# A change to a kernel

A Trainium2 kernel in Tile for eight cores. Each change is traced through the code before it is run; then its result is given, and at the end why.

## The inputs

From the reference program:

~~~python
kernel_name = 'mk_prb_d1_jaxref_r8_cccf64'
~~~

The reference program's inputs, by name, type and shape, before any split over the cores:

~~~text
L0_attn_h: bfloat16 [4, 512, 256]
L0_attn_w_q_a: bfloat16 [256, 192]
L0_attn_g_q_a: bfloat16 [192]
L0_attn_w_q_b: bfloat16 [192, 3072]
L0_attn_w_kv_a: bfloat16 [256, 128]
L0_attn_g_kv_a: bfloat16 [64]
L0_attn_w_kv_b: bfloat16 [64, 4096]
L0_attn_w_o: bfloat16 [2048, 256]
L0_ffn_router_w: bfloat16 [64, 256]
L0_ffn_w_gate: bfloat16 [64, 256, 96]
L0_ffn_w_up: bfloat16 [64, 256, 96]
L0_ffn_w_down: bfloat16 [64, 96, 256]
~~~

## The kernel

This version passes the check below.

~~~python
import numpy as np
import ml_dtypes
from concourse import mybir
import concourse.bass as bass
BF = mybir.dt.bfloat16
F32 = mybir.dt.float32
ALU = mybir.AluOpType
AF = mybir.ActivationFunctionType
AX = mybir.AxisListType
G8 = [list(range(8))]
ALL = ("core_a", "core_b", "hbm")
SCALE = 1.0 / float(np.sqrt(192.0))
def input_shard_spec():
    return {
        "L0_attn_h": (("core_a", "core_b"), None, None),
        "L0_attn_w_q_b": (None, ALL),
        "L0_attn_w_kv_b": (None, ALL),
        "L0_attn_w_o": (ALL, None),
        "L0_ffn_w_gate": (ALL, None, None),
        "L0_ffn_w_up": (ALL, None, None),
        "L0_ffn_w_down": (ALL, None, None),
    }
def _tables():
    bf = ml_dtypes.bfloat16
    p = np.arange(128)
    ident = np.eye(128)
    ones = np.ones((128, 128))
    strict = (p[:, None] < p[None, :]).astype(np.float64)
    iota1 = np.broadcast_to((np.arange(64) + 1)[None, :, None], (128, 64, 2)).reshape(128, 128)
    scan = np.broadcast_to((np.arange(8) > 0)[None, None, :], (128, 8, 8)).reshape(128, 64)
    e2 = np.concatenate([np.eye(64), np.eye(64)], 0)
    dsel = np.zeros((128, 4, 8))
    for c in range(4):
        dsel[0::2, c, 2 * c] = 1
        dsel[1::2, c, 2 * c + 1] = 1
    inv = 1.0 / 10000.0 ** (np.arange(0, 64, 2) / 64.0)
    def cs(pos):
        f = pos[..., None] * inv
        c = np.concatenate([np.cos(f), np.cos(f)], -1)
        s = np.concatenate([-np.sin(f), np.sin(f)], -1)
        return c, s
    kc, ks = cs((np.arange(4)[None, :] * 128 + p[:, None]).astype(np.float64))
    stat = np.concatenate(
        [ident, strict, iota1, scan, e2, dsel.reshape(128, 32), kc[..., 0:32].reshape(128, 128), ks.reshape(128, 256)], 1
    )
    dyn = []
    for h in range(2):
        pos = (np.arange(2)[:, None] * 256 + 2 * p[None, :] + h).reshape(256).astype(np.float64)
        c, s = cs(pos)
        r = np.arange(64)
        neg = np.where(p[None, :] > 2 * r[:, None] + h, -1e30, 0.0)
        dyn.append(np.concatenate([np.concatenate([c.T, c.T], 0), np.concatenate([s.T, s.T], 0), np.concatenate([neg, neg], 0)], 1))
    return stat.astype(bf), np.stack(dyn, 1).astype(bf)
ORDER = "mm" + "amam" + "aa" + "ma" + "am" + "am" + "amamamammam" + "mamammamm"
def kernel(tc, ins, outs):
    nc = tc.nc
    from contextlib import ExitStack
    ET = mybir.EngineType
    with ExitStack() as es:
        es.enter_context(tc.manual_schedule(engines={ET.PE, ET.Activation, ET.DVE}))
        _Kernel(tc, ins, outs, es).run()
class _Kernel:
    def __init__(self, tc, ins, outs, es):
        self.tc, self.nc, self.ins, self.out, self.es = tc, tc.nc, ins, outs[0], es
        stat_np, dyn_np = _tables()
        self.stat_d = self.nc.inline_tensor(stat_np, name="cst_stat")
        self.dyn_d = self.nc.inline_tensor(dyn_np, name="cst_dyn")
        self.nstat = stat_np.shape[1]
        self.pool = es.enter_context(tc.sbuf_pool(name="sb", bufs=1))
        self.dpool = es.enter_context(tc.sbuf_pool(name="dp", bufs=1))
        self.t1p = es.enter_context(tc.sbuf_pool(name="t1p", bufs=2))
        self.ppool = es.enter_context(tc.sbuf_pool(name="pt", bufs=6))
        self.wk = es.enter_context(tc.psum_pool(name="wk", bufs=2))
        self.sp = es.enter_context(tc.psum_pool(name="sp", bufs=3))
        self.op = es.enter_context(tc.psum_pool(name="op", bufs=1))
    def W(self, dt=F32):
        return self.wk.tile([128, 512 if dt == F32 else 1024], dt, name="w", tag="w")
    def S(self, dt=F32):
        return self.sp.tile([128, 512 if dt == F32 else 1024], dt, name="s", tag="s")
    def O(self, i, dt=F32):
        return self.op.tile([128, 512 if dt == F32 else 1024], dt, name=f"o{i}", tag=f"o{i}")
    def T(self, shape, dt=BF, name=None):
        return self.pool.tile(shape, dt, name=name)
    def gather(self, dst, src, stream):
        with self.tc.collective(replica_groups=G8, shared_outs=[dst], sems=1, stream=stream) as cc:
            (s0,) = cc.sems
            n = cc.remote_dma_broadcast_einops(dst, src, remote_sem=s0, repeat="R p f -> S p R f")
            cc.wait_inc(s0, n, acquire=[dst])
    def a2a(self, dst, src, stream):
        with self.tc.collective(replica_groups=G8, shared_outs=[dst], sems=1, stream=stream) as cc:
            (s0,) = cc.sems
            n = cc.remote_dma_broadcast_einops(dst, src, remote_sem=s0, rearrange="R p S f -> S p R f")
            cc.wait_inc(s0, n, acquire=[dst])
    def run(self):
        self.front()
        a = self.attention()
        m = self.moe()
        for who in ORDER:
            next({"a": a, "m": m}[who], None)
        for _ in m:
            pass
        for _ in a:
            pass
    def warm(self, n):
        for _ in range(n):
            self.nc.tensor.matmul(self.dm[:], self.ones[:], self.warmr[:], start=True, stop=True)
    def front(self):
        nc, T, ins = self.nc, self.T, self.ins
        x = ins["L0_attn_h"]
        wqb = ins["L0_attn_w_q_b"]
        pev = wqb[:, :].rearrange("r (i d) -> r i d", i=2)
        cst = T([128, self.nstat], BF, "cst")
        xb = T([128, 4, 256], BF, "xb")
        self.xo = xo = T([128, 2, 256], BF, "xo")
        wq0 = T([128, 384], BF, "wq0")
        wq1 = T([64, 384], BF, "wq1")
        wkv = T([64, 512], BF, "wkv")
        wo = T([128, 2, 256], BF, "wo")
        pay = T([128, 384], BF, "pay")
        rt = T([64, 256], BF, "rt")
        wqa = T([128, 2, 192], BF, "wqa")
        wkva = T([128, 2, 128], BF, "wkva")
        gq = T([128, 192], BF, "gq")
        gk = T([128, 64], BF, "gk")
        dyn = T([128, 640], BF, "dyn")
        self.wg = wg = T([128, 4, 4, 96], BF, "wg")
        self.wu = wu = T([128, 4, 4, 96], BF, "wu")
        self.wd = wd = T([96, 8, 256], BF, "wd")
        hs = nc.scalar.partition_id() % 2
        nc.sync.dma_start(out=cst[:, 0:128], in_=self.stat_d[:, 0:128])
        nc.scalar.dma_start(
            out=xo[:].unsqueeze(2),
            in_=x[0, :, :].rearrange("(j p h) f -> p j h f", j=2, h=2)[:, :, bass.ds(hs, 1), :],
        )
        nc.sync.dma_start(out=rt[:], in_=ins["L0_ffn_router_w"][:, :])
        nc.sync.dma_start(out=wq0[:], in_=wqb[0:128, :])
        nc.sync.dma_start(out=wq1[:], in_=wqb[128:192, :])
        nc.sync.dma_start(out=wkv[:], in_=ins["L0_attn_w_kv_b"][:, :])
        nc.sync.dma_start(out=xb[:], in_=x[0, :, :].rearrange("(t p) f -> p t f", p=128))
        nc.sync.dma_start(out=wqa[:], in_=ins["L0_attn_w_q_a"][:, :].rearrange("(c p) o -> p c o", c=2))
        nc.sync.dma_start(out=pay[:, 128:256].rearrange("p (i d) -> p i d", i=2), in_=pev[0:128, :, 128:192])
        nc.sync.dma_start(out=pay[64:128, 256:384].rearrange("p (i d) -> p i d", i=2), in_=pev[128:192, :, 128:192])
        nc.sync.dma_start(out=wkva[:], in_=ins["L0_attn_w_kv_a"][:, :].rearrange("(c p) o -> p c o", c=2))
        nc.sync.dma_start(out=cst[:, 128:], in_=self.stat_d[:, 128:])
        nc.sync.dma_start(out=gq[:], in_=ins["L0_attn_g_q_a"][:].unsqueeze(0).to_broadcast([128, 192]))
        nc.sync.dma_start(out=gk[:], in_=ins["L0_attn_g_kv_a"][:].unsqueeze(0).to_broadcast([128, 64]))
        nc.sync.dma_start(out=wo[:], in_=ins["L0_attn_w_o"][:, :].rearrange("(i p) o -> p i o", i=2))
        o = 0
        def cut(n):
            nonlocal o
            o += n
            return cst[:, o - n : o]
        ident, strict, iota1, scan, e2, dsel, kcos, ksin = (cut(n) for n in (128, 128, 128, 64, 64, 32, 128, 256))
        self.ident, self.strict, self.iota1, self.scan, self.e2, self.dsel = ident, strict, iota1, scan, e2, dsel
        self.qcos, self.qsin, self.neg = dyn[:, 0:256], dyn[:, 256:512], dyn[:, 512:640]
        self.warmr = T([128, 512], BF, "warmr")
        self.ones = ones = T([128, 128], BF, "ones")
        nc.vector.memset(ones[:], 1.0)
        nc.vector.memset(self.warmr[:], 1.0)
        nh = T([128, 8], F32, "nh")
        nc.gpsimd.memset(nh[:], -0.5)
        self.kk = kk = T([128, 4, 130], BF, "kk")
        nc.gpsimd.memset(kk[:, :, 128:129], 1.0)
        self.hm = T([96, 2, 4, 64, 2], BF, "hm")
        self.zs = T([128, 8, 8], BF, "zs")
        self.part = T([128, 2, 8, 256], BF, "part")
        nc.gpsimd.memset(self.zs[:], 0.0)
        nc.gpsimd.memset(self.hm[:], 0.0)
        for j in range(2):
            nc.gpsimd.memset(self.part[:, j, 4:8, :], 0.0)
        self.dm = self.O(2)
        self.warm(4)
        st = T([128, 6, 6], F32, "st")
        mv = T([128, 6, 2], F32, "mv")
        nm = T([128, 6], F32, "nm")
        ve = T([128, 6], F32, "ve")
        rs = T([128, 6], F32, "rs")
        nmr = T([128, 2], F32, "nmr")
        xc = T([128, 6, 256], BF, "xc")
        ve6 = T([128, 6], F32, "ve6")
        rr = T([128, 6], F32, "rr")
        m6 = T([128, 6], F32, "m6")
        ms = T([128, 8], F32, "ms")
        sq = T([128, 192], BF, "sq")
        pr = self.O(0, BF)
        for c in range(2):
            nc.tensor.transpose(pr[:, c * 64 : c * 64 + 64], rt[:, c * 128 : c * 128 + 128], ident[0:64, 0:64])
        wrT = T([128, 2, 64], BF, "wrT")
        nc.scalar.copy(wrT[:], pr[:, 0:128].rearrange("p (c n) -> p c n", c=2))
        pto = self.S(BF)
        for j in range(2):
            for c in range(2):
                nc.tensor.transpose(pto[:, c * 256 + j * 128 : c * 256 + j * 128 + 128], xo[:, j, c * 128 : c * 128 + 128], ident)
        xoT = T([128, 2, 256], BF, "xoT")
        nc.scalar.copy(xoT[:], pto[:, 0:512].rearrange("p (c n) -> p c n", c=2))
        for j in range(2):
            nc.vector.bn_stats(st[:, j, :], xo[:, j, :])
        for j in range(2):
            nc.vector.bn_aggr(mv[:, j, :], st[:, j, :])
        nc.vector.tensor_scalar_add(ve[:, 0:2], mv[:, 0:2, 1], 1e-5)
        nc.gpsimd.tensor_tensor(rs[:, 0:2], ve[:, 0:2], nh[:, 0:2], op=ALU.pow)
        nc.vector.tensor_scalar_mul(nm[:, 0:2], mv[:, 0:2, 0], -1.0)
        for j in range(2):
            nc.vector.tensor_scalar(xc[:, j, :], xo[:, j, :], mv[:, j, 0:1], None, op0=ALU.subtract)
        nc.vector.tensor_scalar_mul(ve6[:, 0:2], ve[:, 0:2], 1e-6)
        plg = self.O(1)
        for c in range(2):
            nc.tensor.matmul(plg[:, 256:320], ones[:], wrT[:, c, :], start=(c == 0), stop=(c == 1))
        pt = self.W(BF)
        for i in range(2):
            nc.tensor.transpose(pt[:, i * 192 : i * 192 + 128], wq0[:, i * 192 : i * 192 + 128], ident)
            nc.tensor.transpose(pt[:, i * 192 + 128 : i * 192 + 192], wq1[:, i * 192 : i * 192 + 128], ident[0:64, 0:64])
        wsb = T([128, 64], F32, "wsb")
        nc.vector.tensor_copy(wsb[:], plg[:, 256:320])
        for j in range(2):
            for c in range(2):
                nc.tensor.matmul(plg[:, j * 64 : j * 64 + 64], xoT[:, c, j * 128 : j * 128 + 128], wrT[:, c, :], start=(c == 0), stop=(c == 1))
        ptc = self.S(BF)
        for j in range(2):
            for c in range(2):
                nc.tensor.transpose(ptc[:, c * 256 + j * 128 : c * 256 + j * 128 + 128], xc[:, j, c * 128 : c * 128 + 128], ident)
        for i in range(2):
            nc.tensor.transpose(pt[:, 384 + i * 64 : 448 + i * 64], wkv[:, i * 256 : i * 256 + 128], ident[0:64, 0:64])
            nc.tensor.transpose(pt[:, 512 + i * 64 : 576 + i * 64], wkv[:, i * 256 + 128 : i * 256 + 256], ident[0:64, 0:64])
        wT = T([128, 640], BF, "wT")
        self.xns = xns = T([128, 2, 4, 64], BF, "xns")
        lg = T([128, 2, 64], F32, "lg")
        mx = T([128, 2, 8], F32, "mx")
        Ms = T([128, 8, 2, 8], BF, "Ms")
        nb = T([128, 2], F32, "nb")
        ex = T([128, 2, 64], F32, "ex")
        em = T([128, 2, 64], F32, "em")
        Z = T([128, 2], F32, "Z")
        s8 = T([128, 2], F32, "s8")
        den = T([128, 2], F32, "den")
        rden = T([128, 2], F32, "rden")
        Ws = T([128, 8, 2, 8], BF, "Ws")
        qn = T([128, 2, 256], BF, "qn")
        nc.scalar.copy(wT[:], pt[:, 0:640])
        for j in range(2):
            nc.vector.scalar_tensor_tensor(lg[:, j, :], wsb[:], nm[:, j : j + 1], plg[:, j * 64 : j * 64 + 64], op0=ALU.mult, op1=ALU.add)
        nc.vector.tensor_tensor(nmr[:], nm[:, 0:2], rs[:, 0:2], op=ALU.mult)
        for j in range(2):
            nc.scalar.activation(xns[:, j], xo[:, j, :].rearrange("p (q c) -> p c q", c=4), AF.Identity, bias=nmr[:, j : j + 1], scale=rs[:, j : j + 1])
        for j in range(2):
            nc.vector.max(mx[:, j, :], lg[:, j, :])
        for j in range(2):
            nc.vector.tensor_scalar(Ms[:, :, j, :], lg[:, j, :].rearrange("p (s e) -> p s e", s=8), mx[:, j, 7:8], None, op0=ALU.is_ge)
        self.Mr = Mr = T([128, 8, 16], BF, "Mr")
        self.a2a(Mr[:], Ms[:].rearrange("p s j e -> p s (j e)"), "c")
        self.xall = xall = T([128, 8, 512], BF, "xall")
        self.gather(xall[:], xns[:].rearrange("p j c q -> p (j c q)"), "a")
        xcoT = T([128, 2, 256], BF, "xcoT")
        nc.vector.tensor_copy(xcoT[:], ptc[:, 0:512].rearrange("p (c n) -> p c n", c=2))
        nc.vector.scalar_tensor_tensor(nb[:], mx[:, :, 0], -1.0, rs[:, 0:2], op0=ALU.mult, op1=ALU.mult)
        for j in range(2):
            nc.scalar.activation(ex[:, j, :], lg[:, j, :], AF.Exp, bias=nb[:, j : j + 1], scale=rs[:, j : j + 1], accum_out=Z[:, j : j + 1])
        self.warm(1)
        pm = self.W()
        for i in range(2):
            wuk = wT[:, 384 + i * 64 : 448 + i * 64]
            nc.tensor.matmul(pm[:, i * 64 : i * 64 + 64], wT[:, i * 192 : i * 192 + 128], wuk, start=True, stop=True)
            nc.tensor.matmul(pm[0:64, 128 + i * 64 : 192 + i * 64], wT[:, i * 192 + 128 : i * 192 + 192], wuk, start=True, stop=True)
        nc.vector.tensor_copy(pay[:, 0:128], pm[:, 0:128])
        nc.vector.tensor_copy(pay[0:64, 256:384], pm[0:64, 128:256])
        self.wall = wall = T([128, 8, 384], BF, "wall")
        self.wvo = wvo = T([128, 8, 256], BF, "wvo")
        self.gather(wall[:], pay[:], "b")
        for hf in range(2):
            pa = slice(64 * hf, 64 * hf + 64)
            es_ = slice(4 * hf, 4 * hf + 4)
            for w_, nme in ((wg, "L0_ffn_w_gate"), (wu, "L0_ffn_w_up")):
                nc.gpsimd.tensor_copy(w_[64 * hf : 64 * hf + 1, 0, 0, 0:1], pay[64 * hf : 64 * hf + 1, 0:1])
                nc.sync.dma_start(out=w_[pa].rearrange("p e c f -> p e (c f)"), in_=ins[nme][es_, :, :].rearrange("e (p c) f -> p e (c f)", c=4))
        nc.gpsimd.tensor_copy(wd[0:1, 0, 0:1], pay[0:1, 256:257])
        nc.sync.dma_start(out=wd[:], in_=ins["L0_ffn_w_down"][:, :, :].rearrange("e f o -> f e o"))
        nc.scalar.dma_start(out=dyn[:].unsqueeze(1), in_=self.dyn_d[:, bass.ds(hs, 1), :])
        pq = self.S()
        for j in range(2):
            for c in range(2):
                nc.tensor.matmul(pq[:, j * 192 : j * 192 + 192], xcoT[:, c, j * 128 : j * 128 + 128], wqa[:, c, :], start=(c == 0), stop=(c == 1))
        for j in range(2):
            nc.scalar.activation(sq[:], pq[:, j * 192 : j * 192 + 192], AF.Square, accum_out=ms[:, j : j + 1])
        pm2 = self.O(0)
        for i in range(2):
            nc.tensor.matmul(pm2[i * 64 : i * 64 + 64, 0:256], wT[:, 512 + i * 64 : 576 + i * 64], wo[:, i, :], start=True, stop=True)
        self.warm(3)
        for t in range(2, 6):
            nc.vector.bn_stats(st[:, t, :], xb[:, t - 2, :])
        for t in range(2, 6):
            nc.vector.bn_aggr(mv[:, t, :], st[:, t, :])
        nc.vector.tensor_scalar_mul(nm[:, 2:6], mv[:, 2:6, 0], -1.0)
        nc.vector.tensor_scalar_add(ve[:, 2:6], mv[:, 2:6, 1], 1e-5)
        nc.gpsimd.tensor_tensor(rs[:, 2:6], ve[:, 2:6], nh[:, 2:6], op=ALU.pow)
        nc.vector.scalar_tensor_tensor(m6[:, 0:2], ms[:, 0:2], 1.0 / 192, ve6[:, 0:2], op0=ALU.mult, op1=ALU.add)
        nc.gpsimd.tensor_tensor(rr[:, 0:2], m6[:, 0:2], nh[:, 0:2], op=ALU.pow)
        nc.vector.tensor_scalar_mul(ve6[:, 2:6], ve[:, 2:6], 1e-6)
        for j in range(2):
            nc.vector.scalar_tensor_tensor(
                em[:, j, :].rearrange("p (s e) -> p s e", s=8),
                ex[:, j, :].rearrange("p (s e) -> p s e", s=8),
                1.0,
                Ms[:, :, j, :],
                op0=ALU.mult,
                op1=ALU.mult,
                accum_out=s8[:, j : j + 1],
            )
        nc.vector.scalar_tensor_tensor(den[:], Z[:], 1e-20, s8[:], op0=ALU.mult, op1=ALU.add)
        self.slots_a()
        nc.vector.reciprocal(rden[:], den[:])
        for j in range(2):
            nc.vector.tensor_scalar(Ws[:, :, j, :], em[:, j, :].rearrange("p (s e) -> p s e", s=8), rden[:, j : j + 1], None, op0=ALU.mult)
        self.Wr = Wr = T([128, 8, 16], BF, "Wr")
        self.a2a(Wr[:], Ws[:].rearrange("p s j e -> p s (j e)"), "c")
        for j in range(2):
            nc.vector.scalar_tensor_tensor(qn[:, j, 0:192], pq[:, j * 192 : j * 192 + 192], rr[:, j : j + 1], gq[:], op0=ALU.mult, op1=ALU.mult)
        nc.vector.tensor_copy(qn[:, :, 192:256], qn[:, :, 128:192])
        self.slots_b()
        self.warm(1)
        self.slots_c()
        self.build_D(0, 4)
        ptb = self.W(BF)
        xcT = T([128, 2, 512], BF, "xcT")
        for t in range(2, 6):
            nc.scalar.activation(xc[:, t, :], xb[:, t - 2, :], AF.Identity, bias=nm[:, t : t + 1])
        for t in range(4):
            for c in range(2):
                nc.tensor.transpose(ptb[:, c * 512 + t * 128 : c * 512 + t * 128 + 128], xc[:, 2 + t, c * 128 : c * 128 + 128], ident)
            if t < 3:
                self.warm(1)
        pqt = self.S(BF)
        for j in range(2):
            for c in range(2):
                nc.tensor.transpose(pqt[:, c * 256 + j * 128 : c * 256 + j * 128 + 128], qn[:, j, c * 128 : c * 128 + 128], ident)
        self.qT = qT = T([128, 2, 256], BF, "qT")
        self.warm(3)
        for c in range(2):
            nc.scalar.copy(xcT[:, c], ptb[:, c * 512 : c * 512 + 512])
        pkv = self.O(1)
        for t in range(4):
            for c in range(2):
                nc.tensor.matmul(pkv[:, t * 128 : t * 128 + 128], xcT[:, c, t * 128 : t * 128 + 128], wkva[:, c, :], start=(c == 0), stop=(c == 1))
        pkv3 = pkv[:].rearrange("p (t d) -> p t d", t=4)
        for t in range(4):
            nc.scalar.activation(sq[:, 0:64], pkv3[:, t, 0:64], AF.Square, accum_out=ms[:, 2 + t : 3 + t])
        kp = T([128, 4, 64], F32, "kp")
        k1 = T([128, 4, 64], F32, "k1")
        k2 = T([128, 4, 64], F32, "k2")
        for t in range(4):
            nc.scalar.activation(kp[:, t, :], pkv3[:, t, 64:128], AF.Copy, scale=rs[:, 2 + t : 3 + t])
        nc.scalar.copy(qT[:], pqt[:, 0:512].rearrange("p (c n) -> p c n", c=2))
        pvo = T([128, 256], BF, "pvo")
        nc.scalar.copy(pvo[:], pm2[:, 0:256])
        self.gather(wvo[:], pvo[:], "b")
        nc.vector.scalar_tensor_tensor(m6[:, 2:6], ms[:, 2:6], 1.0 / 64, ve6[:, 2:6], op0=ALU.mult, op1=ALU.add)
        nc.gpsimd.tensor_tensor(rr[:, 2:6], m6[:, 2:6], nh[:, 2:6], op=ALU.pow)
        self.build_D(4, 8)
        kc3 = kcos.rearrange("p (t d) -> p t d", t=4).unsqueeze(2).to_broadcast([128, 4, 2, 32])
        ks3 = ksin.rearrange("p (t d) -> p t d", t=4)
        nc.vector.tensor_tensor(k1[:].rearrange("p t (a d) -> p t a d", a=2), kp[:].rearrange("p t (a d) -> p t a d", a=2), kc3, op=ALU.mult)
        nc.vector.tensor_tensor(k2[:, :, 0:32], kp[:, :, 32:64], ks3[:, :, 0:32], op=ALU.mult)
        nc.vector.tensor_tensor(k2[:, :, 32:64], kp[:, :, 0:32], ks3[:, :, 32:64], op=ALU.mult)
        for t in range(4):
            nc.vector.scalar_tensor_tensor(kk[:, t, 64:128], pkv3[:, t, 0:64], rr[:, 2 + t : 3 + t], gk[:], op0=ALU.mult, op1=ALU.mult)
        nc.vector.tensor_tensor(kk[:, :, 0:64], k1[:], k2[:], op=ALU.add)
        self.kT = T([128, 2, 512], BF, "kT")
    def keys_T(self):
        nc, kk, kT = self.nc, self.kk, self.kT
        pkt = self.S(BF)
        for a in (1, 0):
            for t in range(4):
                for hf in range(2):
                    nc.tensor.transpose(pkt[64 * hf : 64 * hf + 64, a * 512 + t * 128 : a * 512 + t * 128 + 128], kk[:, t, a * 64 : a * 64 + 64], self.ident)
        nc.scalar.copy(kT[:], pkt[:].rearrange("p (a n) -> p a n", a=2))
    def slots_a(self):
        nc, T, Mr = self.nc, self.T, self.Mr
        M5 = Mr[:].rearrange("p (b h) (j e) -> p b h j e", h=2, j=2)
        S2 = T([128, 4, 2, 8], BF, "S2")
        pre = T([128, 64], BF, "pre")
        nc.vector.tensor_tensor(S2[:], M5[:, :, 0], M5[:, :, 1], op=ALU.add)
        nc.vector.tensor_copy(self.zs[:, :, 1:8], S2[:].rearrange("p b j e -> p e (b j)")[:, :, 0:7])
        nc.vector.tensor_tensor_scan(pre[:], self.scan, self.zs[:].rearrange("p e k -> p (e k)"), 0.0, op0=ALU.mult, op1=ALU.add)
        self.S2, self.pre = S2, pre
    def slots_b(self):
        nc, S2, pre = self.nc, self.S2, self.pre
        self.pc = pc = self.W()
        nc.tensor.matmul(pc[:, 0:64], self.strict, S2[:].rearrange("p b j e -> p (b j e)"), start=True, stop=False)
        nc.tensor.matmul(pc[:, 0:64], self.ones[:], pre[:].rearrange("p (e k) -> p k e", e=8), start=False, stop=True)
    def slots_c(self):
        nc, T, Mr = self.nc, self.T, self.Mr
        cnt = T([128, 4, 2, 16], F32, "cnt")
        Pp = T([128, 4, 2, 16], BF, "Pp")
        M4 = Mr[:].rearrange("p (b h) f -> p b h f", h=2)
        pc3 = self.pc[:, 0:64].rearrange("p (b f) -> p b f", b=4)
        nc.vector.tensor_copy(cnt[:, :, 0, :], pc3)
        nc.vector.tensor_tensor(cnt[:, :, 1, :], pc3, M4[:, :, 0], op=ALU.add)
        nc.vector.scalar_tensor_tensor(
            Pp[:].rearrange("p b h f -> p (b h f)"),
            cnt[:].rearrange("p b h f -> p (b h f)"),
            1.0,
            Mr[:].rearrange("p r f -> p (r f)"),
            op0=ALU.add,
            op1=ALU.mult,
        )
        self.Pv = Pp[:].rearrange("p b h (j e) -> p (b h) j e", j=2)
        self.D = {}
        self.tiles = [(2 * b + h, j) for b in range(2) for j in range(2) for h in range(2)]
    def build_D(self, a, b):
        io3 = self.iota1.rearrange("p (s e) -> p s e", e=2).unsqueeze(1).to_broadcast([128, 4, 64, 2])
        for r, j in self.tiles[a:b]:
            d = self.dpool.tile([128, 4, 64, 2], BF, name=f"D{r}_{j}")
            pv = self.Pv[:, r, j, :].rearrange("p (c e) -> p c e", e=2).unsqueeze(2).to_broadcast([128, 4, 64, 2])
            self.nc.vector.tensor_tensor(d[:], io3, pv, op=ALU.is_equal)
            self.D[r, j] = d
    def moe(self):
        nc, T, D, tiles = self.nc, self.T, self.D, self.tiles
        nt = len(tiles)
        pg = [self.W(), self.W()]
        for n_, (r, j) in enumerate(tiles):
            for c in range(4):
                for hf in range(2):
                    nc.tensor.matmul(
                        pg[c // 2][64 * hf : 64 * hf + 64, (c % 2) * 256 : (c % 2) * 256 + 256],
                        self.xall[:, r, j * 256 + c * 64 : j * 256 + c * 64 + 64],
                        D[r, j][:].rearrange("p c s e -> p (c s e)")[:, hf * 256 : hf * 256 + 256],
                        start=(n_ == 0 and c % 2 == 0),
                        stop=(n_ == nt - 1),
                        skip_group_check=True,
                    )
            if n_ % 2:
                yield
        xbT = T([128, 4, 256], BF, "xbT")
        for h in range(2):
            nc.vector.tensor_copy(xbT[:, 2 * h : 2 * h + 2, :], pg[h][:].rearrange("p (c n) -> p c n", c=2))
        pw = self.W()
        for c in range(4):
            for n_, (r, j) in enumerate(tiles):
                nc.tensor.matmul(
                    pw[:, c * 8 : c * 8 + 8],
                    D[r, j][:, c].rearrange("p s e -> p (s e)"),
                    self.Wr[:, r, j * 8 : j * 8 + 8],
                    start=(n_ == 0),
                    stop=(n_ == nt - 1),
                )
        ws0 = T([128, 32], F32, "ws0")
        wsl = T([128, 4], F32, "wsl")
        nc.vector.tensor_tensor(ws0[:], pw[:, 0:32], self.dsel, op=ALU.mult)
        nc.vector.reduce_sum(wsl[:], ws0[:].rearrange("p (c e) -> p c e", c=4), axis=AX.X)
        yield
        xbv = xbT[:].rearrange("p k (c s e) -> p k c e s", c=2, e=2)
        pgu = [self.W(), self.W()]
        for e in range(4):
            for k, w_ in enumerate((self.wg, self.wu)):
                for c in range(4):
                    for hf in range(2):
                        pa = slice(64 * hf, 64 * hf + 64)
                        nc.tensor.matmul(
                            pgu[hf][0:96, k * 256 + e * 64 : k * 256 + e * 64 + 64],
                            w_[pa, e, c, :],
                            xbv[pa, c, e // 2, e % 2, :],
                            start=(c == 0),
                            stop=(c == 3),
                        )
            if e == 1:
                yield
        th = T([96, 2, 256], F32, "th")
        ga = T([96, 2, 256], F32, "ga")
        hm = self.hm
        for hf in range(2):
            nc.scalar.activation(th[:, hf, :], pgu[hf][0:96, 0:256], AF.Tanh, scale=0.5)
        for hf in range(2):
            nc.vector.scalar_tensor_tensor(ga[:, hf, :], th[:, hf, :], 1.0, pgu[hf][0:96, 0:256], op0=ALU.add, op1=ALU.mult)
            gav = ga[:, hf, :].rearrange("p (c e s) -> p c e s", c=2, e=2)
            puv = pgu[hf][0:96, 256:512].rearrange("p (c e s) -> p c e s", c=2, e=2)
            for el in range(2):
                nc.vector.scalar_tensor_tensor(hm[:, el, 2 * hf : 2 * hf + 2, :, el], gav[:, :, el], 0.5, puv[:, :, el], op0=ALU.mult, op1=ALU.mult)
        yield
        DT = T([128, 4, nt, 128], BF, "DT")
        def dt(c):
            pd = self.W(BF)
            for q, (r, j) in enumerate(tiles):
                nc.tensor.transpose(pd[:, q * 128 : q * 128 + 128], D[r, j][:, c].rearrange("p s e -> p (s e)"), self.ident)
            nc.vector.tensor_copy(DT[:, c].rearrange("p q n -> p (q n)"), pd[:])
        dt(0)
        yield
        dt(1)
        yield
        yb = T([128, 4, 256], BF, "yb")
        for c2 in range(2):
            py = self.W()
            for c1 in range(2):
                for i in range(2):
                    c = 2 * c2 + c1
                    nc.tensor.matmul(py[:, c1 * 256 : c1 * 256 + 256], hm[:, i, c].rearrange("p s e -> p (s e)"), self.wd[:, 2 * c + i, :], start=(i == 0), stop=(i == 1))
            for c1 in range(2):
                c = 2 * c2 + c1
                if c1:
                    nc.scalar.activation(yb[:, c, :], py[:, c1 * 256 : c1 * 256 + 256], AF.Copy, scale=wsl[:, c : c + 1])
                else:
                    nc.vector.tensor_scalar(yb[:, c, :], py[:, c1 * 256 : c1 * 256 + 256], wsl[:, c : c + 1], None, op0=ALU.mult)
        yield
        dt(2)
        yield
        dt(3)
        yield
        self.res = T([128, 2, 256], F32, "res")
        moe = T([128, 2, 256], BF, "moe")
        for j in (1, 0):
            for r2 in range(2):
                pp = self.W()
                for r1 in range(2):
                    r = 2 * r2 + r1
                    for c in range(4):
                        nc.tensor.matmul(pp[:, r1 * 256 : r1 * 256 + 256], DT[:, c, tiles.index((r, j)), :], yb[:, c, :], start=(c == 0), stop=(c == 3))
                nc.vector.tensor_copy(self.part[:, j, 2 * r2 : 2 * r2 + 2, :].rearrange("p r f -> p (r f)"), pp[:])
                yield
            with self.tc.collective(replica_groups=G8, shared_outs=[moe[:, j, :]], shared_ins=[self.part[:, j]], sems=1, stream="ca"[j]) as cc:
                (s0,) = cc.sems
                n = cc.remote_dma_broadcast_einops(moe[:, j, :], self.part[:, j], remote_sem=s0, reduce="R p S f -> S p f", op=ALU.add)
                cc.wait_inc(s0, n, acquire=[moe[:, j, :]], acquire_for_writing=[self.part[:, j]])
            nc.gpsimd.tensor_tensor(self.res[:, j, :], moe[:, j, :], self.xo[:, j, :], op=ALU.add)
            yield
    def queries(self):
        nc, T, wall, qT, t1p = self.nc, self.T, self.wall, self.qT, self.t1p
        self.psw = psw = T([128, 8, 2, 2, 64], BF, "psw")
        for s, src, cp in ((0, wall[:, :, 128:256], nc.vector.tensor_copy), (1, wall[:, :, 256:384], nc.scalar.copy)):
            lo = 64 * s
            v = src[lo:128].rearrange("p r (i t f) -> p r i t f", i=2, t=2)
            dst = psw[lo:128, :, s].rearrange("p r i (t f) -> p r i t f", t=2)
            for t in range(2):
                cp(dst[:, :, :, t, :], v[:, :, :, 1 - t, :])
        self.X = X = T([128, 8, 256], BF, "X")
        self.Y = Y = T([128, 8, 256], BF, "Y")
        qc2 = self.qcos.unsqueeze(1).to_broadcast([128, 2, 256])
        qs2 = self.qsin.unsqueeze(1).to_broadcast([128, 2, 256])
        for g in range(4):
            P1, PA, P2 = (self.O(0), self.O(1), self.O(2)) if g % 2 == 0 else (self.S(), self.S(), self.S())
            for i in range(2):
                r = 2 * g + i
                cs_ = slice(i * 256, i * 256 + 256)
                nc.tensor.matmul(P1[:, cs_], wall[:, r, 128:256], qT[:, 0, :], start=True, stop=False)
                nc.tensor.matmul(PA[:, cs_], wall[:, r, 0:128], qT[:, 0, :], start=True, stop=False)
                nc.tensor.matmul(P1[:, cs_], wall[64:128, r, 256:384], qT[64:128, 1, :], start=False, stop=True)
                nc.tensor.matmul(PA[:, cs_], wall[0:64, r, 256:384], qT[0:64, 1, :], start=False, stop=True)
            for i in range(2):
                r = 2 * g + i
                cs_ = slice(i * 256, i * 256 + 256)
                nc.tensor.matmul(P2[:, cs_], psw[:, r, 0].rearrange("p i f -> p (i f)"), qT[:, 0, :], start=True, stop=False)
                nc.tensor.matmul(P2[:, cs_], psw[64:128, r, 1].rearrange("p i f -> p (i f)"), qT[64:128, 1, :], start=False, stop=True)
            if g == 0:
                self.keys_T()
            t1 = t1p.tile([128, 2, 256], BF, name="t1")
            t2 = t1p.tile([128, 2, 256], BF, name="t2")
            Xg = X[:, 2 * g : 2 * g + 2, :]
            nc.vector.tensor_tensor(t1[:], P1[:].rearrange("p (i n) -> p i n", i=2), qc2, op=ALU.mult)
            nc.scalar.copy(Y[:, 2 * g : 2 * g + 2, :], PA[:].rearrange("p (i n) -> p i n", i=2))
            if g < 2:
                nc.vector.tensor_tensor(t2[:], P2[:].rearrange("p (i n) -> p i n", i=2), qs2, op=ALU.mult)
            else:
                tb = t1p.tile([128, 2, 256], BF, name="tb")
                nc.scalar.copy(tb[:], P2[:].rearrange("p (i n) -> p i n", i=2))
                nc.vector.tensor_tensor(t2[:], tb[:], qs2, op=ALU.mult)
            nc.vector.tensor_tensor(Xg, t1[:], t2[:], op=ALU.add)
            yield
    def attention(self):
        nc, T, X, kT, kk = self.nc, self.T, None, self.kT, self.kk
        yield from self.queries()
        X, Y = self.X, self.Y
        fin = T([128, 2, 256], BF, "fin")
        every = T([128, 2, 8, 256], BF, "every")
        neg, e2 = self.neg, self.e2
        def home(hd):
            return (hd // 8, hd % 8) if hd % 8 < 7 else (2, hd // 8)
        pend = None
        for j in (1, 0):
            O = [self.O(i) for i in range(3)]
            fresh = [True] * 3
            units = [(0, 128, None), (1, 128, None), (2, 128, 0), (3, 64, 0)] if j else [(0, 128, 0), (1, 64, 0)]
            rl = T([128, 16], F32, f"rl{j}")
            on = T([128, 16, 64], BF, f"on{j}")
            oT = T([128, 8, 128], BF, f"oT{j}")
            def pv(un, kt, nq, ck, Ps):
                for hf in range(2):
                    for a in range(4):
                        bk, sl = home(2 * (ck * 4 + a) + hf)
                        dst = O[bk][:, sl * 65 : sl * 65 + 65]
                        nc.tensor.matmul(
                            dst if nq == 128 else dst[64:128],
                            Ps[hf][:, a * nq : a * nq + nq],
                            kk[:, kt, 64:129],
                            start=fresh[bk],
                            stop=un == len(units) - 1,
                            skip_group_check=True,
                        )
                        fresh[bk] = False
                if un < len(units) - 1:
                    return
                for bk, n, sl, h0 in ((ck, 7, 0, 8 * ck), (2, 1, ck, 8 * ck + 7)):
                    ov = O[bk][:, sl * 65 : (sl + n) * 65].rearrange("p (a d) -> p a d", d=65)
                    nc.vector.reciprocal(rl[:, h0 : h0 + n], ov[:, :, 64])
                    nc.vector.tensor_tensor(on[:, h0 : h0 + n, :], ov[:, :, 0:64], rl[:, h0 : h0 + n].unsqueeze(2).to_broadcast([128, n, 64]), op=ALU.mult)
            def outp(ck):
                pot = self.W(BF)
                for r in range(4):
                    nc.tensor.transpose(pot[:, r * 128 : r * 128 + 128], on[:, 8 * ck + 2 * r : 8 * ck + 2 * r + 2, :].rearrange("p a d -> p (a d)"), self.ident)
                nc.vector.tensor_copy(oT[:, 4 * ck : 4 * ck + 4].rearrange("p r n -> p (r n)"), pot[:, 0:512])
            last = None
            for ck in range(2):
                pr_ = slice(ck * 4, ck * 4 + 4)
                for un, (kt, nq, dg) in enumerate(units):
                    ps = [self.S(), self.S()]
                    q0 = j * 128 + (128 - nq)
                    svs = [ps[hf][:, 0 : 4 * nq].rearrange("p (a n) -> p a n", a=4) for hf in range(2)]
                    pas = [slice(64 * hf, 64 * hf + 64) for hf in range(2)]
                    ksl = slice(kt * 128, kt * 128 + 128)
                    for hf in range(2):
                        nc.tensor.matmul(svs[hf], kT[pas[hf], 0, ksl], X[pas[hf], pr_, q0 : q0 + nq], start=True, stop=False)
                    if dg is not None:
                        for hf in range(2):
                            nc.tensor.matmul(svs[hf][:, :, 0:64], neg[pas[hf], :], e2[pas[hf], :].unsqueeze(1).to_broadcast([64, 4, 64]), start=False, stop=False)
                    for hf in range(2):
                        nc.tensor.matmul(svs[hf], kT[pas[hf], 1, ksl], Y[pas[hf], pr_, q0 : q0 + nq], start=False, stop=True)
                    Ps = []
                    for hf in range(2):
                        P = self.ppool.tile([128, 512], BF, name="P")
                        nc.scalar.activation(P[:, 0 : 4 * nq], ps[hf][:, 0 : 4 * nq], AF.Exp, scale=SCALE)
                        Ps.append(P)
                    if pend is not None:
                        pend()
                    pend = lambda a=(un, kt, nq, ck, Ps), f=pv: f(*a)
                    yield
                    if last is not None and un == 1:
                        last()
                        last = None
                last = lambda ck=ck, f=outp: f(ck)
            pend()
            pend = None
            last()
            yield
            pf = self.W()
            for r in range(8):
                nc.tensor.matmul(pf[:, 0:256], oT[:, r, :], self.wvo[:, r, :], start=(r == 0), stop=(r == 7))
            yield
            nc.vector.tensor_tensor(fin[:, j, :], pf[:, 0:256], self.res[:, j, :], op=ALU.add)
            self.gather(every[:, j], fin[:, j, :], "b")
            ov = self.out[:, :, :].rearrange("b (j p h) f -> j p b h f", j=2, h=2)
            nc.sync.dma_start(out=ov[j], in_=every[:, j].rearrange("p (b h) f -> p b h f", h=2))
~~~

## The check

Each version is built for the chip and then run in the instruction-level simulator with its race detector on. The run must end, and the outputs must be finite and agree with the reference within bounds. A version can fail by a data race, a semaphore race, a deadlock, NaN or inf, wrong values, a read of memory that it has not written, or a refusal by the build. The simulator fills memory that was never written with NaN and refuses most reads of bytes that still belong to an earlier tile. Tile gives a tile its slot at its first write; tiles of one tag take their slots in the order in which the code first writes them, while other ready work may be reordered; a deadlock over slots is found when the kernel is built.

## Change 1, to the kernel above

~~~diff
--- before.py
+++ after.py
@@ -51,7 +51,7 @@
         neg = np.where(p[None, :] > 2 * r[:, None] + h, -1e30, 0.0)
         dyn.append(np.concatenate([np.concatenate([c.T, c.T], 0), np.concatenate([s.T, s.T], 0), np.concatenate([neg, neg], 0)], 1))
     return stat.astype(bf), np.stack(dyn, 1).astype(bf)
-ORDER = "mm" + "amam" + "aa" + "ma" + "am" + "am" + "amamamammam" + "mamammamm"
+ORDER = "a" + "mm" + "amam" + "a" + "ma" + "am" + "am" + "amamamammam" + "mamammamm"
 def kernel(tc, ins, outs):
     nc = tc.nc
     from contextlib import ExitStack
@@ -169,7 +169,7 @@
         for j in range(2):
             nc.gpsimd.memset(self.part[:, j, 4:8, :], 0.0)
         self.dm = self.O(2)
-        self.warm(4)
+        self.warm(8)
         st = T([128, 6, 6], F32, "st")
         mv = T([128, 6, 2], F32, "mv")
         nm = T([128, 6], F32, "nm")
@@ -210,6 +210,7 @@
         for i in range(2):
             nc.tensor.transpose(pt[:, i * 192 : i * 192 + 128], wq0[:, i * 192 : i * 192 + 128], ident)
             nc.tensor.transpose(pt[:, i * 192 + 128 : i * 192 + 192], wq1[:, i * 192 : i * 192 + 128], ident[0:64, 0:64])
+        self.warm(2)
         wsb = T([128, 64], F32, "wsb")
         nc.vector.tensor_copy(wsb[:], plg[:, 256:320])
         for j in range(2):
@@ -255,7 +256,7 @@
         nc.vector.scalar_tensor_tensor(nb[:], mx[:, :, 0], -1.0, rs[:, 0:2], op0=ALU.mult, op1=ALU.mult)
         for j in range(2):
             nc.scalar.activation(ex[:, j, :], lg[:, j, :], AF.Exp, bias=nb[:, j : j + 1], scale=rs[:, j : j + 1], accum_out=Z[:, j : j + 1])
-        self.warm(1)
+        self.warm(4)
         pm = self.W()
         for i in range(2):
             wuk = wT[:, 384 + i * 64 : 448 + i * 64]
@@ -284,7 +285,7 @@
         pm2 = self.O(0)
         for i in range(2):
             nc.tensor.matmul(pm2[i * 64 : i * 64 + 64, 0:256], wT[:, 512 + i * 64 : 576 + i * 64], wo[:, i, :], start=True, stop=True)
-        self.warm(3)
+        self.warm(7)
         for t in range(2, 6):
             nc.vector.bn_stats(st[:, t, :], xb[:, t - 2, :])
         for t in range(2, 6):
@@ -292,9 +293,18 @@
         nc.vector.tensor_scalar_mul(nm[:, 2:6], mv[:, 2:6, 0], -1.0)
         nc.vector.tensor_scalar_add(ve[:, 2:6], mv[:, 2:6, 1], 1e-5)
         nc.gpsimd.tensor_tensor(rs[:, 2:6], ve[:, 2:6], nh[:, 2:6], op=ALU.pow)
+        self.slots_a()
+        self.slots_b()
+        self.warm(2)
         nc.vector.scalar_tensor_tensor(m6[:, 0:2], ms[:, 0:2], 1.0 / 192, ve6[:, 0:2], op0=ALU.mult, op1=ALU.add)
         nc.gpsimd.tensor_tensor(rr[:, 0:2], m6[:, 0:2], nh[:, 0:2], op=ALU.pow)
         nc.vector.tensor_scalar_mul(ve6[:, 2:6], ve[:, 2:6], 1e-6)
+        self.slots_c()
+        self.build_D(0, 3)
+        for j in range(2):
+            nc.vector.scalar_tensor_tensor(qn[:, j, 0:192], pq[:, j * 192 : j * 192 + 192], rr[:, j : j + 1], gq[:], op0=ALU.mult, op1=ALU.mult)
+        nc.vector.tensor_copy(qn[:, :, 192:256], qn[:, :, 128:192])
+        self.build_D(3, 5)
         for j in range(2):
             nc.vector.scalar_tensor_tensor(
                 em[:, j, :].rearrange("p (s e) -> p s e", s=8),
@@ -306,19 +316,12 @@
                 accum_out=s8[:, j : j + 1],
             )
         nc.vector.scalar_tensor_tensor(den[:], Z[:], 1e-20, s8[:], op0=ALU.mult, op1=ALU.add)
-        self.slots_a()
         nc.vector.reciprocal(rden[:], den[:])
         for j in range(2):
             nc.vector.tensor_scalar(Ws[:, :, j, :], em[:, j, :].rearrange("p (s e) -> p s e", s=8), rden[:, j : j + 1], None, op0=ALU.mult)
+        self.build_D(5, 8)
         self.Wr = Wr = T([128, 8, 16], BF, "Wr")
         self.a2a(Wr[:], Ws[:].rearrange("p s j e -> p s (j e)"), "c")
-        for j in range(2):
-            nc.vector.scalar_tensor_tensor(qn[:, j, 0:192], pq[:, j * 192 : j * 192 + 192], rr[:, j : j + 1], gq[:], op0=ALU.mult, op1=ALU.mult)
-        nc.vector.tensor_copy(qn[:, :, 192:256], qn[:, :, 128:192])
-        self.slots_b()
-        self.warm(1)
-        self.slots_c()
-        self.build_D(0, 4)
         ptb = self.W(BF)
         xcT = T([128, 2, 512], BF, "xcT")
         for t in range(2, 6):
@@ -326,8 +329,7 @@
         for t in range(4):
             for c in range(2):
                 nc.tensor.transpose(ptb[:, c * 512 + t * 128 : c * 512 + t * 128 + 128], xc[:, 2 + t, c * 128 : c * 128 + 128], ident)
-            if t < 3:
-                self.warm(1)
+        self.warm(2)
         pqt = self.S(BF)
         for j in range(2):
             for c in range(2):
@@ -354,7 +356,6 @@
         self.gather(wvo[:], pvo[:], "b")
         nc.vector.scalar_tensor_tensor(m6[:, 2:6], ms[:, 2:6], 1.0 / 64, ve6[:, 2:6], op0=ALU.mult, op1=ALU.add)
         nc.gpsimd.tensor_tensor(rr[:, 2:6], m6[:, 2:6], nh[:, 2:6], op=ALU.pow)
-        self.build_D(4, 8)
         kc3 = kcos.rearrange("p (t d) -> p t d", t=4).unsqueeze(2).to_broadcast([128, 4, 2, 32])
         ks3 = ksin.rearrange("p (t d) -> p t d", t=4)
         nc.vector.tensor_tensor(k1[:].rearrange("p t (a d) -> p t a d", a=2), kp[:].rearrange("p t (a d) -> p t a d", a=2), kc3, op=ALU.mult)
@@ -366,12 +367,13 @@
         self.kT = T([128, 2, 512], BF, "kT")
     def keys_T(self):
         nc, kk, kT = self.nc, self.kk, self.kT
-        pkt = self.S(BF)
+        pkt = self.W(BF)
         for a in (1, 0):
             for t in range(4):
                 for hf in range(2):
                     nc.tensor.transpose(pkt[64 * hf : 64 * hf + 64, a * 512 + t * 128 : a * 512 + t * 128 + 128], kk[:, t, a * 64 : a * 64 + 64], self.ident)
-        nc.scalar.copy(kT[:], pkt[:].rearrange("p (a n) -> p a n", a=2))
+        nc.scalar.copy(kT[:, 0], pkt[:, 0:512])
+        nc.vector.tensor_copy(kT[:, 1], pkt[:, 512:1024])
     def slots_a(self):
         nc, T, Mr = self.nc, self.T, self.Mr
         M5 = Mr[:].rearrange("p (b h) (j e) -> p b h j e", h=2, j=2)
@@ -534,7 +536,7 @@
         qc2 = self.qcos.unsqueeze(1).to_broadcast([128, 2, 256])
         qs2 = self.qsin.unsqueeze(1).to_broadcast([128, 2, 256])
         for g in range(4):
-            P1, PA, P2 = (self.O(0), self.O(1), self.O(2)) if g % 2 == 0 else (self.S(), self.S(), self.S())
+            P1, PA, P2 = (self.O(0), self.O(1), self.O(2)) if g % 2 else (self.S(), self.S(), self.S())
             for i in range(2):
                 r = 2 * g + i
                 cs_ = slice(i * 256, i * 256 + 256)
@@ -547,7 +549,7 @@
                 cs_ = slice(i * 256, i * 256 + 256)
                 nc.tensor.matmul(P2[:, cs_], psw[:, r, 0].rearrange("p i f -> p (i f)"), qT[:, 0, :], start=True, stop=False)
                 nc.tensor.matmul(P2[:, cs_], psw[64:128, r, 1].rearrange("p i f -> p (i f)"), qT[64:128, 1, :], start=False, stop=True)
-            if g == 0:
+            if g == 1:
                 self.keys_T()
             t1 = t1p.tile([128, 2, 256], BF, name="t1")
             t2 = t1p.tile([128, 2, 256], BF, name="t2")
~~~

### Trace

**Step 1. The diff, hunk by hunk.**
- `ORDER`: a new leading `"a"`, and `"aa"` shrinks to `"a"`. The number of `a` turns is unchanged, but each of the first ones moves earlier relative to `m`.
- `warm(4)` to `warm(8)`, a new `warm(2)` after the `pt` transposes, `warm(1)` to `warm(4)`, `warm(3)` to `warm(7)`: more matmuls into `self.dm`, tag `o2`.
- `slots_a`, `slots_b`, a `warm(2)`, `slots_c`, `build_D` and the `qn` writes move ahead of the `em` writes. `build_D` is split 0-3, 3-5, 5-8. Tiles touched include `S2`, `pre`, `pc` (tag `w`), `cnt`, `Pp`, `D`.
- The old copies of those calls go, the per-`t` `warm(1)` becomes one `warm(2)`, and the later `build_D(4, 8)` goes.
- `keys_T`: `pkt` changes from tag `s` to tag `w`; its evacuation is split between ACT and DVE.
- `queries`: the parity of O and S swaps; `keys_T` is called at `g == 1`.

**Step 2. The extra warms.** `warm` issues `nc.tensor.matmul(self.dm[:], self.ones[:], self.warmr[:], start=True, stop=True)`. Both operands are memset on DVE before the first call. The next tile of tag `o2` is `self.O(2)` in `queries`, now at g=1, after every warm. Nothing reads `dm`, and all its writers sit earlier on PE. This closes: the first new `o2` stands behind all of `front`.

**Step 3. The moved slot work.** Who writes `Mr` before `slots_a`? `self.a2a(Mr[:], Ms...)` precedes it, with `cc.wait_inc(s0, n, acquire=[dst])`. `Ms` is written on DVE before that, so the earlier DVE wait holds back nothing that the exchange needs. `self.zs` is memset in `front`, and `self.scan` is cut from `cst`. `slots_b` reads `S2` and `pre`, written just above. `slots_c` sets `self.Pv` and `self.tiles` before `build_D(0, 3)`. The split covers indices 0-2, 3-4 and 5-7, so all eight `D` tiles exist before `moe` starts.

**Step 4. The moved `qn`.** It reads `pq`, `rr[:, 0:2]` and `gq`. `rr[:, 0:2]` is produced by the gpsimd `pow` placed just above `slots_c`. Its input `m6` needs `ms` from the ACT squares and `ve6[:, 0:2]`, both earlier. No cycle arises.

**Step 5. Tag `w` in `front`.** The pool is `tc.psum_pool(name="wk", bufs=2)`. First writes come in the order `pt`, `pm`, `pc`, `ptb`. `pt` is released by `nc.scalar.copy(wT[:], pt[:, 0:640])`, so `pc` can take its slot. `pm` is released by the two `pay` copies, so `ptb` follows. `pc` is last read in `slots_c`; `ptb` by the `xcT` copies. All of these precede `moe`, so both slots come free for `pg`.

**Step 6. Tag `s` in `front` and at g=0.** With three slots the order is `pto`, `ptc`, `pq`, `pqt`, then P1, PA, P2 of g=0. `pto` is read by the `xoT` copy, `ptc` by `xcoT`, `pq` by `qn`, and `pqt` by the `qT` copy. Every release lies in `front`. For g=1, `o0` held `pm2` (read by the `pvo` copy) and `o1` held `pkv` (last read by the `kk` writes). These also close.

**Step 7. The turns, by hand.** `ORDER` now begins `a m m a m a m a ...`. `moe` yields `if n_ % 2`, so each of its first four turns does two tiles:
- turn 1, `a`: `queries` g=0, on S tiles, no `keys_T`.
- turn 2, `m`: `pg = [self.W(), self.W()]`, matmuls for n_=0,1.
- turn 3, `m`: n_=2,3.
- turn 4, `a`: g=1, O tiles, then `self.keys_T()`.
- turn 5, `m`: n_=4,5.
- turn 6, `a`: g=2.
- turn 7, `m`: n_=6,7.
- turn 8, `a`: g=3.

The next `m` turn starts with `nc.vector.tensor_copy(xbT[...], pg[h][:]...)`, the only read of `pg`.

**Step 8. Does `pkt` find a slot at turn 4?** `pkt = self.W(BF)` needs one of the two `w` slots. Both were first written in turn 2: each `n_` runs c=0..3, and `pg[c // 2]` covers `pg[0]` and `pg[1]`. Their accumulation lasts until `stop=(n_ == nt - 1)` with nt=8, in turn 7. Their readers come after turn 7. So at turn 4 both slots are held, and `pkt` must wait for the `xbT` copy of `pg[0]`.

**Step 9. Could the release overtake?** The `xbT` copy needs the matmuls for n_=4..7. In code order these stand on PE after the `pkt` transposes. The kernel enters `tc.manual_schedule(engines={ET.PE, ET.Activation, ET.DVE})`, which by its name and arguments keeps those three engines in the written order, so the PE matmuls of turns 5 and 7 cannot be taken first. DVE has the same knot: `nc.vector.tensor_copy(kT[:, 1], pkt[:, 512:1024])` stands before the `xbT` copies, and it waits on `pkt`.

The cycle is: `pkt` transposes wait for the release of `pg[0]`; the release waits for the `xbT` copy; the copy waits for matmuls n_=4..7; those stand behind the `pkt` transposes on PE.

The code before the change drew `pkt` from tag `s`, whose holders at g=0 were all finished `front` tiles, so no such knot existed there.

**Step 10. The remaining places.** `kT[:, 0]` on ACT and `kT[:, 1]` on DVE read one bank. The Trainium skill's PSUM page warns that two engines on one bank and quadrant collide, even on reads; Tile orders same-bank accesses within a tensor, so this alone is no fault. The split covers all 1024 columns of `pkt`, with a=0 at 0-511 and a=1 at 512-1023, matching `kT`. At bf16, `[128, 1024]` is 2 KiB, one bank. The pool total stays 2+3+3=8 banks.

**Step 11. Weighing.** Slot reasoning in `front` holds, operands are legal, and each moved read has its writer ahead of it. One fault remains: a third live `w` tile at turn 4 with `bufs=2`, its release behind it on both PE and DVE. It does not depend on timing. A different outcome would need manual scheduling to let PE reorder those matmuls. The forecast is that the build will report a deadlock over slots when it places the first `pkt` transpose.

Verdict before the run: it deadlocks (chance of passing: 4 in 100).

### Result

The version deadlocked.

~~~text
concourse.bass_interp.DeadlockException: Deadlock detected!
Tile w_522 (needed by I-523, InstMatmult from kernel.py::374) is waiting for a slot of tag 'w' (without tag= or offset=, a tile's tag is its name) of pool 'wk' (bufs=2); all of that tag's slots are held by w_473, w_474.
If the tiles on a line above must be live at the same time, raise bufs= for their tag or give some of them another tag.
Core 0, ins I-524, InstMatmult from kernel.py::374 deadlocked waiting for instruction I-523, InstMatmult from kernel.py::374 to start in instruction I-524
Core 0, ins I-525, InstMatmult from kernel.py::374 deadlocked waiting for instruction I-523, InstMatmult from kernel.py::374 to start in instruction I-525
Core 0, ins I-527, InstMatmult from kernel.py::374 deadlocked waiting for instruction I-524, InstMatmult from kernels/tile_own_9
~~~

## Trying a fix

Steps 8 and 9 found it: w_522, needed by I-523 and likely `pkt`, waits for tag `w` of pool `wk` (bufs=2), held by w_473 and w_474, likely `pg`. The message is cut after I-527. `pkt` needs a tag whose holders are already finished: `s`, left by g=0.

~~~diff
--- before.py
+++ after.py
@@ -368,5 +368,5 @@
     def keys_T(self):
         nc, kk, kT = self.nc, self.kk, self.kT
-        pkt = self.W(BF)
+        pkt = self.S(BF)
         for a in (1, 0):
             for t in range(4):
~~~

At `g == 1` the three `s` slots hold P1, PA and P2 of g=0, whose reads by `t1`, `Y` and `t2` are all written earlier. `pkt` takes the first. At g=2 the new P2 needs the slot of `pkt`, after both `kT` copies. The eight PSUM banks stay. The risk is a fault hidden further on, but attention draws its next `w` tile only in `outp`, outside the lives of `pg` and `pgu`, so a pass is likely. Chance of passing: 91 in 100.

The patched version passed the check.

The run confirms that a third `w` tile at g=1 was the fault and that no fault behind it fails the check; the patched version was not run on a chip. The patch cures the fault for the check. It gives up the move of `pkt` to tag `w` and makes P2 of g=2 wait for both `kT` copies.

## Why change 1 failed

A PSUM tile drawn between the turns of another generator needs a slot of its tag that is free, or whose release does not depend on work that a fixed engine order puts behind that tile's own instructions. The fault comes from `bufs=2` on `wk` together with a fixed order on PE, where the last matmuls into `pg` stand behind the transposes. Before the change tag `s` protected `keys_T`: its slots were never held by the two long-lived `pg` tiles.

On a chip. The build stops while the instructions are being ordered, so no program exists and nothing reaches a chip.

The trace in hindsight. The forecast was right, and steps 7 to 9 decided it. Step 1 is inexact in one detail: `build_D(5, 8)` stands after the `em` and `Ws` writes, not ahead of them, and the forecast does not rest on it. Step 9 takes the fixed PE order from the name and arguments of `manual_schedule`, whose body is not printed. The deadlock fits that inference but does not prove it for PE alone: matmuls taken ahead of the transposes would have let `pg` finish, but with a fixed order on DVE the `xbT` copies would still stand behind the `kT[:, 1]` copy, which waits on `pkt`. The patched version passes with the swap of O and S, the call at `g == 1` and the split evacuation in place, so none of these by itself was at fault in the check.

To carry over. When a PSUM tile moves to another tag or its call moves between interleaved generators, list which tiles of that tag are live at that turn and whether their releases depend on work that stands behind the new tile on an engine with a fixed order.
